# A change to a kernel

A Trainium2 kernel in raw Bass. Each change is traced through the code before it is run; then its result is given, and at the end why.

## The inputs

From the reference program:

~~~python
kernel_name = 'mk_gnn_resnorm_d2_gnn_r32_80f83f'
~~~

The reference program's inputs, by name, type and shape:

~~~text
x: float32 [3125, 16]
src: int32 [100000]
dst: int32 [100000]
edge_attr_8: float32 [100000, 8]
node_vec1: float32 [3125, 1]
L0_gnn_W_msg_tp: float32 [16, 8, 16]
L0_gnn_W_msg_lin: float32 [16, 16]
L0_gnn_W_upd_tp: float32 [16, 16, 16]
L0_gnn_W_upd_lin: float32 [16, 16]
L1_gnn_W1: float32 [64, 32]
L1_gnn_b1: float32 [64]
L1_gnn_W2: float32 [16, 64]
L1_gnn_b2: float32 [16]
~~~

## The kernel

This version passes the check below. Parts that the changes do not touch are left out, as marked.

~~~python
from contextlib import ExitStack
import concourse.bass as bass
from concourse import mybir
ALU = mybir.AluOpType
ACT = mybir.ActivationFunctionType
F32 = mybir.dt.float32
BF16 = mybir.dt.bfloat16
I16 = mybir.dt.int16
I32 = mybir.dt.int32
AX = mybir.AxisListType.X
EP = 125
CH = 16
Q = 4
QC = CH // Q
P = 128
NB = 5
NA = 5
BLOCKS = NA * NB
WIN = 2
PADB = 32
LEAD = 6
STEPS = 4
PARTS = 3
NORM_EPS = 1e-5
DEG_FLOOR = 1e-5
UNIT_FLOOR = 1e-12
def bcast(ap, shape):
    return ap.broadcast_to(list(shape))
class Chain:
    def __init__(self, eng, sem, per_step=0):
        self.eng, self.sem, self.per, self.base, self.k = eng, sem, per_step, 0, 0
    def step(self, s):
        assert self.k in (0, self.per)
        self.base, self.k = s * self.per, 0
    def link(self, ins):
        self.k += 1
        ins.then_inc(self.sem, 1)
        self.eng.wait_ge(self.sem, self.base + self.k)
def run_tiles(eng, tiles, front, back):
    for s in range(3):
        front(s, s % 2)
        if s:
            back(s - 1, (s - 1) % 2)
    with eng.Fori(3, tiles - 2, 2) as i:
        front(i, 1)
        back(i - 1, 0)
        front(i + 1, 0)
        back(i, 1)
    front(tiles - 1, 1)
    back(tiles - 2, 0)
    back(tiles - 1, 1)
def run_steps(eng, tiles, step, depth):
    for t in range(LEAD):
        step(t, t)
    with eng.Fori(LEAD, tiles - STEPS + 1, STEPS) as i:
        for u in range(STEPS):
            step(i + u, LEAD + u)
    for t in range(tiles, tiles + depth):
        step(t, t)
def landed(s, k, dmas, slots=2):
    return s * (16 // slots * dmas) + (16 - 16 // slots * k) * dmas
def live(t, j, tiles):
    return -1 if isinstance(t, int) and not 0 <= t - j < tiles else 0
def early(s, n):
    return isinstance(s, int) and s < n
def gnn_resnorm_kernel(nc, x, src, dst, dst_flat, edge_attr, w_msg_tp, w_msg_lin, w_upd_tp, w_upd_lin,
                       w1_t, b1, w2_t, b2, out):
    N, D = x.shape
    E = dst_flat.shape[0]
    DE = edge_attr.shape[2] // CH
    HID = b1.shape[0]
    S = E // (EP * CH)
    C = S * CH
    FULLB, TAIL = N // P, N % P
    KM = D * DE
    MW = PARTS * D + 2
    TE = EP * CH
    RW = D + 1
    HALF = CH // 2
    UPD = (BLOCKS + 1) // 2
    GW = NA * MW
    YW = PARTS * D
    YG = NA * YW
    NT = NB * P
    assert S * EP * CH == E and S % 2 == 0 and (S - LEAD) % STEPS == 0 and KM == P and BLOCKS * P >= N and 2 * HID == P
    with ExitStack() as ctx:
        def sb(name, shape, dt=F32):
            return ctx.enter_context(nc.sbuf_tensor(name, shape, dt))
        def ps(name, shape):
            return ctx.enter_context(nc.psum_tensor(name, shape, F32))
        def sem(name):
            return ctx.enter_context(nc.semaphore(name))
        table_s = nc.dram_tensor("table_s", (BLOCKS * P, 2 * D), F32, kind="Internal").ap()
        dst16 = nc.dram_tensor("dst16", (E,), I16, kind="Internal").ap()
        table_d = nc.dram_tensor("table_d", (BLOCKS * P, 2 * D), F32, kind="Internal").ap()
# ... lines 96 to 147 left out
        base = sb("base", [1, S])
        near_row = sb("near_row", [1, S])
        base_i = sb("base_i", [1, S], I32)
        near = sb("near", [1, 1])
# ... lines 152 to 277 left out
        N_WEIGHT_DMAS = 2 + 16 + 3 + 2 + 2 + 2
# ... lines 279 to 284 left out
            def load_attr(s, k):
                sp.dma_start(attr[:, k].rearrange("p c j -> p (c j)"),
                             edge_attr[bass.ds(s, 1)].rearrange("o p f -> (o p) f")).then_inc(attr_in[k], 16)
# ... lines 288 to 308 left out
            def load_dst(s, k, landed_in):
                sp.dma_start(dst_all[:, k, :],
                             bcast(dst16.rearrange("(s e) -> s e", s=S)[bass.ds(s, 1), :], (P, TE))).then_inc(landed_in[k], 16)
# ... lines 312 to 344 left out
        def _(pool):
# ... lines 346 to 349 left out
            def hold(signal, count):
                pool.wait_ge(signal, count)
                pool.sem_inc(pool_held, 1)
            def gather(rows, table, which, k, c, signal):
                nc.gpsimd.indirect_dma_start(
                    rows, None, table, bass.IndirectOffsetOnAxis(ap=idx_now[:, k, which, c:c + 1], axis=0)
                ).then_inc(signal, 16)
            def place_indices(which, s, k, copied, count):
                nc.gpsimd.tensor_copy(idx_now[:, k, which, :],
                                      idx[which][:, bass.ds(s * CH, CH)]).then_inc(copied, 1)
                hold(copied, count)
            def first_rows(s, k):
                if not early(s, 2):
                    hold(outer_made, s - 1)
                place_indices(1, s, k, idx_placed, s + 1)
                for c in range(CH):
                    gather(xj[:, k, c, :], x, 1, k, c, rows_in[k])
            def second_rows(s, k):
                if not early(s, 2):
                    hold(msg2_made, s - 1)
                place_indices(0, s, k, idx2_placed, s * 2 + 1)
                place_indices(1, s, k, idx2_placed, s * 2 + 2)
                for c in range(CH):
                    gather(gath[:, k, c, 0:2, :].rearrange("p a d -> p (a d)"), table_s, 0, k, c, rows2_in[k])
                    gather(gath[:, k, c, 2:4, :].rearrange("p a d -> p (a d)"), table_d, 1, k, c, rows2_in[k])
            def source_rows(s, r):
                if not early(s, 4):
                    hold(msg2_made, s - 3)
                place_indices(0, s, r, idx2_placed, s + 1)
                for c in range(CH):
                    gather(gath[:, r, c, 0:2, :].rearrange("p a d -> p (a d)"), table_s, 0, r, c, near_rows[r])
# ... lines 381 to 402 left out
        def _(pe):
            T = nc.tensor
            def clear_acc(done):
                for bank in range(3):
                    ins = T.matmul(acc[:, bank, :], zeros[:, 0:P], zeros[:], start=True, stop=False,
                                   skip_group_check=True)
                ins.then_inc(done, 1)
            def find_windows():
                pe.wait_ge(ends_dve, 1)
                T.transpose(tp[0:2 * S, 0, 0:EP], ends[:].rearrange("p t s -> p (t s)"),
                            ident[0:EP, 0:EP]).then_inc(ends_pe, 1)
                pe.wait_ge(ends_dve, 2)
                T.transpose(tp[0:1, 1, 0:2 * S], end_col[:], ident[0:2 * S, 0:2 * S]).then_inc(ends_pe, 1)
                pe.wait_ge(ends_dve, 3)
                row = base_row[:].rearrange("p s w -> p (s w)")
                T.matmul(mm[:, 0, 0:S * WIN], ones_row[:], row, start=True, stop=True)
                T.transpose(mm[0:S * WIN, 1, 0:1], row, ident[0:1, 0:1]).then_inc(ends_pe, 1)
            def turn(s, k, q):
                if q == 0:
                    pe.wait_ge(outer_made, s + 1)
                if not (early(s, 1) and q < 2):
                    pe.wait_ge(turned_out, s * Q + q - 1)
                for j in range(QC):
                    ins = T.transpose(tp[:, q % 2, j * EP:(j + 1) * EP],
                                      outer[:, k, q * QC + j].rearrange("p i j -> p (i j)"), ident[0:EP, 0:EP])
                ins.then_inc(turned_pe, 1)
            def messages(s, k, q, slot):
                pe.wait_ge(turned_out, s * Q + q + 1)
                if q == 0 and not early(s, 1 + slot):
                    pe.wait_ge(msg_made, s - slot)
                for j in range(QC):
                    c = q * QC + j
                    ins = T.matmul(mm[0:EP, k * slot, c * D:(c + 1) * D], outer_t[:, q % 2, j * EP:(j + 1) * EP],
                                   w_msg[:], start=True, stop=True)
                ins.then_inc(msg_pe, 1)
# ... lines 438 to 452 left out
            def add_sources(s, k, chunks, products, made, onehots, done):
# ... lines 454 to 457 left out
                for c in chunks:
                    for b in range(NB):
                        ins = T.matmul(acc[:, b // 2, (b % 2) * width:(b % 2) * width + width],
                                       hots[:, k, c, b * P:(b + 1) * P],
                                       products[:, k, c].rearrange("p a m -> p (a m)"),
                                       start=False, stop=False, skip_group_check=True)
                if chunks.stop == CH and done is not None:
                    ins.then_inc(done, 1)
            def near_first(t, r):
                def turn_if(q):
                    if 0 <= live(t, 1, S):
                        turn(t - 1, (r - 1) % 2, q)
                def msg_if(q):
                    if 0 <= live(t, 1, S):
                        messages(t - 1, (r - 1) % 2, q, 0)
                def pick_if(half):
                    if 0 <= live(t, 0, S):
                        pick(t, r % 2, half, ((mm[:, 1, :], vv)[half], 2), PARTS * D, hot_t_made, win_tab_made,
                             picked_out, picked_pe)
                def add_if(first, last):
                    if 0 <= live(t, 3, S):
                        add_sources(t - 3, (r - 3) % 2, range(first, last), prod, prod_made, hots_made, scattered)
# ... lines 480 to 499 left out
            def near_second(t, r):
# ... lines 501 to 515 left out
                def hidden(q):
                    if live(t, 1, S) < 0:
                        return
                    pe.wait_ge(xt_out, s * Q + q + 1)
                    if not (early(s, 1) and q == 0):
                        pe.wait_ge(h_out, s * Q + q)
                    T.matmul(mm[:, 0, 0:QC * EP], w1[:], x_t[:, q % 2, 0:QC * EP],
                             start=True, stop=True).then_inc(h_pe, 1)
                def vectors(q):
                    if live(t, 1, S) < 0:
                        return
                    pe.wait_ge(h_out, s * Q + q + 1)
                    if q == 0 and not early(s, 1):
                        pe.wait_ge(v_out, s)
                    for j in range(QC):
                        c = q * QC + j
                        ins = T.matmul(vv[0:EP, c * 2 * D:(c + 1) * 2 * D], h[:, q % 2, j * EP:(j + 1) * EP],
                                       w2[:], start=True, stop=True)
                    ins.then_inc(v_pe, 1)
                def pick2(half):
                    if 0 <= live(t, 0, S):
                        pick(t, r % 2, half, (tp[:, 1, :], 1), PARTS * RW, hot_t2_made, win_tab2_made,
                             picked2_out, picked2_pe)
                def add(first, last):
                    if live(t, 3, S) < 0:
                        return
                    s3, k3 = t - 3, (r - 3) % 2
                    add_sources(s3, k3, range(first, last), prod2, prod2_made, hots2_made, None)
                    if first == 0 and not early(s3, 1):
                        pe.wait_ge(wtile_out, s3)
# ... lines 546 to 574 left out
            def front(s, k):
                for q in range(Q):
                    turn(s, k, q)
                    if q >= 1:
                        messages(s, k, q - 1, 1)
                messages(s, k, Q - 1, 1)
# ... lines 581 to 597 left out
                def turn2(q):
                    if not (early(s, 1) and q < 2):
                        pe.wait_ge(xt_out, s * Q + q - 1)
                    for j in range(QC):
                        ins = T.transpose(tp[0:2 * D, q % 2, j * EP:(j + 1) * EP],
                                          gath[:, k, q * QC + j, 1:3, :].rearrange("p a d -> p (a d)"),
                                          ident[0:EP, 0:EP])
                    ins.then_inc(xt_pe, 1)
                def hidden(q):
                    pe.wait_ge(xt_out, s * Q + q + 1)
                    if not (early(s, 1) and q < 2):
                        pe.wait_ge(h_out, s * Q + q - 1)
                    T.matmul(mm[:, q % 2, 0:QC * EP], w1[:], x_t[:, q % 2, 0:QC * EP],
                             start=True, stop=True).then_inc(h_pe, 1)
                def vectors(q):
                    pe.wait_ge(h_out, s * Q + q + 1)
                    if q == 0 and not early(s, 1):
                        pe.wait_ge(v_out, s)
                    for j in range(QC):
                        c = q * QC + j
                        ins = T.matmul(vv[0:EP, c * 2 * D:(c + 1) * 2 * D], h[:, q % 2, j * EP:(j + 1) * EP],
                                       w2[:], start=True, stop=True)
                    ins.then_inc(v_pe, 1)
# ... lines 621 to 632 left out
            def back2(s, k):
                for w in range(2):
                    pe.wait_ge(prod2_made, 2 * s + w + 1)
                    for c in range(CH):
                        pe.wait_ge(hot2_made, (2 * s + w) * CH + c + 1)
                        for b in range(NB):
                            ins = T.matmul(acc[:, b // 2, (b % 2) * YG:(b % 2) * YG + YG],
                                           hot[:, c % 4, b * P:(b + 1) * P],
                                           prod2[:, w, c].rearrange("p a m -> p (a m)"),
                                           start=False, stop=False, skip_group_check=True)
                        ins.then_inc(hot2_used, 1)
            def turn_and_apply(source, weights, ready, first):
                pe.wait_ge(node_dve, ready)
                for g in range(4):
                    ins = T.transpose(tp[:, 0, g * P:(g + 1) * P],
                                      source[:, g * 8:(g + 1) * 8, :].rearrange("p g d -> p (g d)"), ident[:])
                ins.then_inc(node_pe, 1)
                pe.wait_ge(node_act, first)
                for g in range(4):
                    ins = T.matmul(mm[:, 0, g * P:(g + 1) * P], turned[:, 0, g * P:(g + 1) * P], weights[:],
                                   start=True, stop=True)
                ins.then_inc(node_pe, 1)
            def upd_turn(n):
                if n >= 2:
                    pe.wait_ge(node_act, n)
                last = min(2, BLOCKS - 2 * n)
                for j in range(last * 2):
                    ins = T.transpose(tp[:, n % 2, j * P:(j + 1) * P],
                                      nouter[:, 2 * n + j // 2, (j % 2) * 8:(j % 2) * 8 + 8, :]
                                      .rearrange("p i h -> p (i h)"), ident[:])
                ins.then_inc(node_pe, 1)
            def upd_apply(n):
                pe.wait_ge(node_act, n + 2)
                for j in range(min(2, BLOCKS - 2 * n)):
                    blk = 2 * n + j
                    for half in range(2):
                        ins = T.matmul(mm[:, 1, blk * D:(blk + 1) * D],
                                       turned[:, n % 2, (2 * j + half) * P:(2 * j + half + 1) * P],
                                       w_upd[:, half, :], start=(half == 0), stop=(half == 1))
                ins.then_inc(node_pe, 1)
            def node_update():
                turn_and_apply(agg, bd_msg, 1, 1)
                pe.wait_ge(node_dve, 2)
                upd_turn(0)
                for n in range(1, UPD):
                    upd_turn(n)
                    upd_apply(n - 1)
                upd_apply(UPD - 1)
                turn_and_apply(aggl, bd_upd, 3, UPD + 3)
                pe.wait_ge(sums_out, 3)
                clear_acc(acc2_zero)
            def mark(done):
                T.matmul(vv[0:2, 0:2], zeros[:, 0:2], zeros[:, 0:2], start=True, stop=True).then_inc(done, 1)
# ... lines 686 to 693 left out
                mark(acc_done)
                pe.wait_ge(cnt_out, 1)
                T.transpose(tp[0:S * WIN, 1, 0:P], counts[:].rearrange("p s w -> p (s w)"), ident[:]).then_inc(cnt_pe, 1)
                pe.wait_ge(cnt_out, 2)
                T.matmul(tp[:, 1, 0:BLOCKS], counts_t[:], select[:], start=True, stop=True).then_inc(cnt_pe, 1)
                node_update()
                run_steps(pe, S, near_second, 3)
                mark(acc2_done)
            with pe.Else():
                run_tiles(pe, S, front, back)
                mark(acc_done)
                node_update()
                run_tiles(pe, S, front2, back2)
                mark(acc2_done)
        @block.scalar
        def _(act):
            A = nc.scalar
            def out_messages(s, k, slot):
                for q in range(Q):
                    act.wait_ge(turned_pe, s * Q + q + 1)
                    if not (early(s, 1) and q < 2):
                        act.wait_ge(msg_pe, s * Q + q - 1)
                    A.activation(outer_t[:, q % 2, 0:QC * EP], tp[:, q % 2, 0:QC * EP], ACT.Copy).then_inc(turned_out, 1)
                act.wait_ge(msg_pe, s * Q + Q)
                if not early(s, 2):
                    act.wait_ge(part_made, s - 1)
                A.activation(msg[:, k].rearrange("p c t d -> p (c t d)")[:, 0:CH * D],
                             mm[0:EP, k * slot, 0:CH * D], ACT.Silu,
                             scale=float(KM) ** -0.5).then_inc(msg_made, 1)
            def place_window(s, k, width, picked, made):
                if not early(s, 2):
                    act.wait_ge(picked, 2 * (s - 1))
                first = act.value_load(base_i[0:1, bass.ds(s, 1)], min_val=0, max_val=BLOCKS - 1)
                A.activation(win_tab[:, k, :, 0:width],
                             rows_tab[:].rearrange("p b t r -> p b (t r)")[:, bass.ds(first, WIN), 0:width],
                             ACT.Copy).then_inc(made, 1)
            def copy_picked(s, banks, width, pe_sem, out_sem):
                for half in range(2):
                    act.wait_ge(pe_sem, 2 * s + half + 1)
                    if half == 0 and not early(s, 1):
                        act.wait_ge(rows_made if width == PARTS * RW else xj_made, s)
                    A.activation(picked[:].rearrange("p c t r -> p (c t r)")[:, half * HALF * width:(half + 1) * HALF * width],
                                 banks[half][0:EP, 0:HALF * width], ACT.Copy).then_inc(out_sem, 1)
            def near_first(t, r):
                if 0 <= live(t, 0, S):
                    place_window(t, r % 2, PARTS * D, picked_pe, win_tab_made)
                if 0 <= live(t, 1, S):
                    out_messages(t - 1, (r - 1) % 2, 0)
                if 0 <= live(t, 0, S):
                    copy_picked(t, (mm[:, 1, :], vv), PARTS * D, picked_pe, picked_out)
                    act.wait_ge(hot_t_made, WIN * (t + 1))
                    for w in range(WIN):
                        if not (early(t, 1) and w == 0):
                            act.wait_ge(counted, WIN * t + w)
                        A.activation(count_junk, hot_t[:, r % 2, w, :], ACT.Copy,
                                     accum_out=counts[:, bass.ds(t, 1), w]).then_inc(counted, 1)
            def near_second(t, r):
                s = t - 1
                def copy(q):
                    act.wait_ge(xt_pe, s * Q + q + 1)
                    if not (early(s, 1) and q < 2):
                        act.wait_ge(h_pe, s * Q + q - 1)
                    A.activation(x_t[:, q % 2, 0:QC * EP], tp[0:2 * D, 0, 0:QC * EP], ACT.Copy).then_inc(xt_out, 1)
                def relu(q):
                    act.wait_ge(h_pe, s * Q + q + 1)
                    if not (early(s, 1) and q < 2):
                        act.wait_ge(v_pe, s * Q + q - 1)
                    A.activation(h[:, q % 2, 0:QC * EP], mm[:, 0, 0:QC * EP], ACT.Relu,
                                 bias=bias1[:, 0:1]).then_inc(h_out, 1)
                if 0 <= live(t, 0, S):
                    place_window(t, r % 2, PARTS * RW, picked2_pe, win_tab2_made)
                if 0 <= live(t, 1, S):
                    for q in range(Q):
                        copy(q)
                        relu(q)
                if 0 <= live(t, 0, S):
                    copy_picked(t, (tp[:, 1, :], tp[:, 1, :]), PARTS * RW, picked2_pe, picked2_out)
                if 0 <= live(t, 3, S):
                    act.wait_ge(scattered2, t - 3 + 1)
                    if not early(t - 3, 1):
                        act.wait_ge(wsum_added, t - 3)
                    A.activation(wtile[:], mm[:, 1, 0:WIN * YW], ACT.Copy).then_inc(wtile_out, 1)
            def front2(s, k):
                def copy(q):
                    act.wait_ge(xt_pe, s * Q + q + 1)
                    if not (early(s, 1) and q < 2):
                        act.wait_ge(h_pe, s * Q + q - 1)
                    A.activation(x_t[:, q % 2, 0:QC * EP], tp[0:2 * D, q % 2, 0:QC * EP], ACT.Copy).then_inc(xt_out, 1)
                def relu(q):
                    act.wait_ge(h_pe, s * Q + q + 1)
                    if not (early(s, 1) and q < 2):
                        act.wait_ge(v_pe, s * Q + q - 1)
                    A.activation(h[:, q % 2, 0:QC * EP], mm[:, q % 2, 0:QC * EP], ACT.Relu,
                                 bias=bias1[:, 0:1]).then_inc(h_out, 1)
                copy(0)
                copy(1)
                relu(0)
                copy(2)
                relu(1)
                copy(3)
                relu(2)
                relu(3)
            def out_messages_two(s, k):
                out_messages(s, k, 1)
            def none(s, k):
                pass
            def copy_sums(done, out_sem):
                act.wait_ge(done, 1)
                for bank in range(3):
                    A.activation(sums[:, bank, :], acc[:, bank, :], ACT.Copy).then_inc(out_sem, 1)
            def give_root(value):
                A.activation(root[:], value[:], ACT.Sqrt).then_inc(root_given, 1)
            def node_update():
                act.wait_ge(node_dve, 1)
                give_root(deg)
                act.wait_ge(node_pe, 1)
                A.activation(turned[:, 0, :], tp[:, 0, :], ACT.Copy).then_inc(node_act, 1)
                for n in range(UPD):
                    act.wait_ge(node_pe, 3 + (0 if n == 0 else 2 * n - 1))
                    if n >= 2:
                        act.wait_ge(node_pe, 3 + 2 * (n - 1))
                    w = min(4, 2 * (BLOCKS - 2 * n)) * P
                    A.activation(turned[:, n % 2, 0:w], tp[:, n % 2, 0:w], ACT.Copy).then_inc(node_act, 1)
                act.wait_ge(node_pe, 2 + 2 * UPD)
                A.activation(aggl[:, 0:BLOCKS, :].rearrange("p b d -> p (b d)"), mm[:, 1, 0:BLOCKS * D], ACT.Silu,
                             scale=float(D * D) ** -0.5).then_inc(node_act, 1)
                act.wait_ge(node_pe, 3 + 2 * UPD)
                A.activation(turned[:, 0, :], tp[:, 0, :], ACT.Copy).then_inc(node_act, 1)
                act.wait_ge(root_asked, 1)
                give_root(stat)
            act.wait_ge(near_known, 1)
            is_near = act.value_load(near_i[0:1, 0:1], min_val=0, max_val=1)
            with act.If(is_near == 1):
                act.wait_ge(tab_made, 1)
                run_steps(act, S, near_first, 3)
                copy_sums(acc_done, sums_out)
                act.wait_ge(cnt_pe, 1)
                A.activation(counts_t[:], tp[0:S * WIN, 1, 0:P], ACT.Copy).then_inc(cnt_out, 1)
                node_update()
                act.wait_ge(tab_made, 2)
                run_steps(act, S, near_second, 3)
                copy_sums(acc2_done, sums2_out)
            with act.Else():
                run_tiles(act, S, out_messages_two, none)
                copy_sums(acc_done, sums_out)
                node_update()
                run_tiles(act, S, front2, none)
                copy_sums(acc2_done, sums2_out)
            act.wait_ge(root_asked, 2)
            give_root(stat)
        @block.vector
        def _(dve):
            V = nc.vector
            ch = Chain(dve, setup)
            link = ch.link
            V.memset(zeros[:], 0.0)
            V.memset(xn[:], 0.0)
            V.memset(agg[:], 0.0)
            V.memset(aggl[:], 0.0)
            V.memset(bd_msg[:], 0.0)
            V.memset(bd_upd[:], 0.0)
            V.memset(w2[:], 0.0)
            V.memset(ones_row[:], 1.0)
            V.memset(rows_tab[:], 0.0)
            link(V.memset(parts[:], 1.0))
            dve.wait_ge(iota_made, 3)
            link(V.tensor_copy(part_id[:], iota_p[:]))
            link(V.tensor_scalar(ident[:], iota_n[:, 0:P], part_id[:, 0:1], None, ALU.is_equal))
            V.tensor_scalar(part_id[:], part_id[:], 1.0, None, ALU.mult).then_inc(consts_ready, 1)
            dve.wait_ge(consts_ready, 1)
            dve.wait_ge(idx_in, 48)
            V.tensor_copy(dst_short[:], dst_int).then_inc(dst16_made, 1)
            def place(which):
                link(V.tensor_copy(fidx, idx[which][:]))
                link(V.tensor_scalar(span, fidx, float(NT), None, ALU.is_ge))
                for a in range(2, NA):
                    link(V.scalar_tensor_tensor(out=span, in0=fidx, scalar=float(NT * a), in1=span,
                                                op0=ALU.is_ge, op1=ALU.add))
                link(V.scalar_tensor_tensor(out=within[which][:], in0=span, scalar=-float(NT), in1=fidx,
                                            op0=ALU.mult, op1=ALU.add))
                for twice in range(2):
                    ins = V.tensor_tensor(in_span[which][:, :, :, twice],
                                          bcast(iota_n[0:EP, 0:NA].unsqueeze(1), (EP, C, NA)),
                                          bcast(span.unsqueeze(2), (EP, C, NA)), ALU.is_equal)
                link(ins)
            link(V.tensor_copy(fidx, idx[1][:]))
            tiles_of = fidx.rearrange("p (s c) -> p s c", c=CH)
            link(V.tensor_reduce(ends[:, 0, :], tiles_of, AX, ALU.min))
            link(V.tensor_reduce(ends[:, 1, :], tiles_of, AX, ALU.max))
            V.tensor_scalar(ends[:, 1, :], ends[:, 1, :], -1.0, None, ALU.mult).then_inc(ends_dve, 1)
            dve.wait_ge(ends_pe, 1)
            V.tensor_reduce(end_col[:], tp[0:2 * S, 0, 0:EP], AX, ALU.min).then_inc(ends_dve, 1)
            dve.wait_ge(ends_pe, 2)
            link(V.tensor_copy(end_row[:].rearrange("p t s -> p (t s)"), tp[0:1, 1, 0:2 * S]))
            link(V.tensor_tensor(passed, bcast(end_row[:, 0, :].unsqueeze(2), (1, S, BLOCKS - 1)),
                                 bcast(block_start[:].unsqueeze(1), (1, S, BLOCKS - 1)), ALU.is_ge))
            link(V.tensor_reduce(base[:], passed, AX, ALU.add))
            link(V.tensor_copy(base_i[:], base[:]))
            link(V.scalar_tensor_tensor(out=near_row[:], in0=base[:], scalar=float(P), in1=end_row[:, 1, :],
                                        op0=ALU.mult, op1=ALU.add))
            link(V.tensor_scalar(near_row[:], near_row[:], -float(WIN * P), None, ALU.is_gt))
            link(V.tensor_reduce(near[:], near_row[:], AX, ALU.min))
            for w in range(WIN):
                ins = V.tensor_scalar(base_row[:, :, w], base[:], float(w), None, ALU.add)
            ins.then_inc(ends_dve, 1)
            dve.wait_ge(ends_dve, 3)
            V.tensor_copy(near_i[:], near[:]).then_inc(near_known, 1)
            dve.wait_ge(ends_pe, 3)
            link(V.tensor_scalar(window[:].rearrange("p s w -> p (s w)"), mm[:, 0, 0:S * WIN], float(P), None,
                                 ALU.mult))
            link(V.tensor_tensor(within[1][:].rearrange("p (s c) -> p s c", c=CH), tiles_of,
                                 bcast(window[0:EP, :, 0].unsqueeze(2), (EP, S, CH)), ALU.subtract))
            link(V.tensor_scalar(window[:].rearrange("p s w -> p (s w)"), window[:].rearrange("p s w -> p (s w)"),
                                 part_id[:, 0:1], None, ALU.add))
            link(V.tensor_copy(base_col[:], mm[0:S * WIN, 1, 0:1]))
            link(V.tensor_scalar(select[:], iota_n[0:S * WIN, 0:BLOCKS], base_col[:, 0:1], None, ALU.is_equal))
            place(0)
            schain = Chain(dve, split_chain, 4)
            wchain = Chain(dve, split2_chain, 5)
            nch = Chain(dve, node_chain)
            nl = nch.link
            def split_messages(s, k):
                schain.step(s)
                dve.wait_ge(msg_made, s + 1)
                m = msg[:, k].rearrange("p c t d -> p (c t d)")[:, 0:CH * D].rearrange("p (c d) -> p c d", c=CH)
                rst = rest[:].rearrange("p c t d -> p (c t d)")[:, 0:CH * D].rearrange("p (c d) -> p c d", c=CH)
                if not early(s, 1):
                    dve.wait_ge(prod_made, s)
                schain.link(V.tensor_copy(parts[:, :, 0:D], m))
                schain.link(V.tensor_tensor(rst, m, parts[:, :, 0:D], ALU.subtract))
                schain.link(V.tensor_copy(parts[:, :, D:2 * D], rst))
                schain.link(V.tensor_tensor(rst, rst, parts[:, :, D:2 * D], ALU.subtract))
                V.tensor_copy(parts[:, :, 2 * D:3 * D], rst).then_inc(part_made, 1)
                dve.wait_ge(part_made, s + 1)
            def spread(target, which, s, source, width):
                full = (EP, CH, NA, width // 2, 2)
                return V.tensor_tensor(
                    target.rearrange("p c a (m t) -> p c a m t", t=2),
                    bcast(source.rearrange("p c (m t) -> p c m t", t=2).unsqueeze(2), full),
                    bcast(in_span[which][:, bass.ds(s * CH, CH), :, :].unsqueeze(3), full), ALU.mult)
            def make_outer(s, k):
                if not early(s, 2):
                    dve.wait_ge(turned_pe, (s - 1) * Q)
                V.tensor_tensor(outer[:, k], bcast(xj[:, k].unsqueeze(3), (EP, CH, D, DE)),
                                bcast(attr[:, k].unsqueeze(2), (EP, CH, D, DE)), ALU.mult).then_inc(outer_made, 1)
            def turned_onehots(s, k, arrived, picked, made):
                dve.wait_ge(arrived[k], landed(s, k, 1))
                if not early(s, 2):
                    dve.wait_ge(picked, 2 * (s - 1))
                    if made is hot_t_made:
                        dve.wait_ge(counted, WIN * (s - 1))
                for w in range(WIN):
                    V.tensor_scalar(hot_t[:, k, w, :], dst_all[:, k, :], window[:, bass.ds(s, 1), w], None,
                                    ALU.is_equal).then_inc(made, 1)
            def source_onehots(s, k, made):
                for c in range(CH):
                    ins = V.tensor_scalar(hots[:, k, c, :], iota_n[0:EP, :], within[0][:, bass.ds(s * CH + c, 1)],
                                          None, ALU.is_equal)
                ins.then_inc(made, 1)
            xchain = Chain(dve, xj_chain, 1)
            rchain = Chain(dve, rows_chain, 3)
            def near_first(t, r):
                if 0 <= live(t, 1, S):
                    s, k = t - 1, (r - 1) % 2
                    xchain.step(s)
                    dve.wait_ge(attr_in[k], landed(s, k, 1))
                    dve.wait_ge(picked_out, 2 * (s + 1))
                    p = picked[:].rearrange("p c t r -> p (c t r)")[:, 0:CH * PARTS * D].rearrange(
                        "p (c t d) -> p c t d", c=CH, t=PARTS)
                    if not early(s, 2):
                        dve.wait_ge(outer_made, s - 1)
                    xchain.link(V.tensor_tensor(xj[:, k], p[:, :, 0, :], p[:, :, 1, :], ALU.add))
                    V.tensor_tensor(xj[:, k], xj[:, k], p[:, :, 2, :], ALU.add).then_inc(xj_made, 1)
                    dve.wait_ge(xj_made, s + 1)
                    make_outer(s, k)
                if 0 <= live(t, 0, S):
                    turned_onehots(t, r % 2, dst_in, picked_pe, hot_t_made)
                if 0 <= live(t, 2, S):
                    s, k = t - 2, (r - 2) % 2
                    split_messages(s, k)
                    if not early(s, 2):
                        dve.wait_ge(scattered, s - 1)
                    spread(prod[:, k], 0, s, parts[:], MW).then_inc(prod_made, 1)
                    source_onehots(s, k, hots_made)
            full = (EP, CH, 2, D)
            hchain = Chain(dve, house_chain, 13)
            def take_vectors(s):
                V.tensor_tensor(v, vv[0:EP, :].rearrange("p (c t d) -> p c t d", c=CH, t=2),
                                bcast(bias2[:].unsqueeze(1), full), ALU.add).then_inc(v_out, 1)
                dve.wait_ge(v_out, s + 1)
            def reflect(s, k, slot):
                hchain.step(s)
                lk = hchain.link
                z = gath[:, slot][:, :, 0:4:3, :]
                m = msg[:, k]
                lk(V.tensor_tensor(sq[:], v, v, ALU.mult))
                lk(V.tensor_reduce(rnorm[:], sq[:], AX, ALU.add))
                lk(V.tensor_scalar(rnorm[:], rnorm[:], UNIT_FLOOR ** 2, 0.5, ALU.max, ALU.mult))
                lk(V.reciprocal(rnorm[:], rnorm[:]))
                lk(V.tensor_tensor(sq[:], v, z, ALU.mult))
                lk(V.tensor_reduce(scal[:], sq[:], AX, ALU.add))
                lk(V.tensor_tensor(scal[:], scal[:], rnorm[:], ALU.mult))
                lk(V.tensor_tensor(sq[:], v, bcast(scal[:].unsqueeze(3), full), ALU.mult))
                lk(V.tensor_tensor(t1[:], z, sq[:], ALU.subtract))
                for w in range(2):
                    ins = V.tensor_tensor(sq[:, :, w, :], v[:, :, w, :], t1[:, :, 1 - w, :], ALU.mult)
                lk(ins)
                lk(V.tensor_reduce(scal[:], sq[:], AX, ALU.add))
                lk(V.tensor_tensor(scal[:], scal[:], rnorm[:], ALU.mult))
                lk(V.tensor_tensor(sq[:], v, bcast(scal[:].unsqueeze(3), full), ALU.mult))
                for w in range(2):
                    ins = V.tensor_tensor(m[:, :, w, :], t1[:, :, 1 - w, :], sq[:, :, w, :], ALU.subtract)
                ins.then_inc(msg2_made, 1)
                dve.wait_ge(msg2_made, s + 1)
            def split_both(s, k):
                wchain.step(s)
                lk = wchain.link
                m = msg[:, k]
                def part(i):
                    return parts2[:, k, :, :, i * D:(i + 1) * D].rearrange("p w c d -> p c w d")
                lk(V.tensor_copy(part(0), m))
                lk(V.tensor_tensor(rest[:], m, part(0), ALU.subtract))
                lk(V.tensor_copy(part(1), rest[:]))
                lk(V.tensor_tensor(rest[:], rest[:], part(1), ALU.subtract))
                lk(V.tensor_copy(part(2), rest[:]))
            def near_second(t, r):
                if 0 <= live(t, 2, S):
                    dve.wait_ge(v_pe, (t - 2 + 1) * Q)
                    take_vectors(t - 2)
                if 0 <= live(t, 1, S):
                    s, slot = t - 1, (r - 1) % 4
                    rchain.step(s)
                    dve.wait_ge(picked2_out, 2 * (s + 1))
                    if not early(s, 4):
                        dve.wait_ge(msg2_made, s - 3)
                    x_d = gath[:, slot, :, 2, :]
                    rchain.link(V.tensor_tensor(picked[:, :, 0, :], picked[:, :, 0, :], picked[:, :, 1, :], ALU.add))
                    V.tensor_tensor(dis_e[:].unsqueeze(2), picked[:, :, 0, D:RW], picked[:, :, 2, D:RW], ALU.add)
                    rchain.link(V.tensor_tensor(x_d, picked[:, :, 0, 0:D], picked[:, :, 2, 0:D], ALU.add))
                    rchain.link(V.tensor_tensor(gath[:, slot, :, 3, :], x_d, bcast(dis_e[:].unsqueeze(2), (EP, CH, D)),
                                                ALU.mult))
                    V.tensor_copy(stat[0:1, 0:1], stat[0:1, 0:1]).then_inc(rows_made, 1)
                if 0 <= live(t, 0, S):
                    turned_onehots(t, r % 2, dst2_in, picked2_pe, hot_t2_made)
                if 0 <= live(t, 4, S):
                    s = t - 4
                    dve.wait_ge(wtile_out, s + 1)
                    first = dve.value_load(base_i[0:1, bass.ds(s, 1)], min_val=0, max_val=BLOCKS - 1)
                    there = wsum[:, bass.ds(first, WIN), :]
                    V.tensor_tensor(there, there, wtile[:].rearrange("p (w m) -> p w m", w=WIN),
                                    ALU.add).then_inc(wsum_added, 1)
                if 0 <= live(t, 2, S):
                    s, k = t - 2, (r - 2) % 2
                    dve.wait_ge(near_rows[(r - 2) % 4], landed(s, (r - 2) % 4, CH, 4))
                    reflect(s, k, (r - 2) % 4)
                    if not early(s, 2):
                        dve.wait_ge(scattered2, s - 1)
                    split_both(s, k)
                    spread(prod2[:, k], 0, s, parts2[:, k, 0], YW).then_inc(prod2_made, 1)
                    for c in range(CH):
                        V.tensor_scalar(win_hot[:, k, c, :], iota_n[0:EP, 0:WIN * P],
                                        within[1][:, bass.ds(s * CH + c, 1)], None, ALU.is_equal)
                    source_onehots(s, k, hots2_made)
            def front(s, k):
                dve.wait_ge(attr_in[k], landed(s, k, 1))
                dve.wait_ge(rows_in[k], landed(s, k, CH))
                make_outer(s, k)
            def back(s, k):
                split_messages(s, k)
                if not early(s, 2):
                    dve.wait_ge(hot_used, (s - 1) * CH)
                spread(prod[:, k], 0, s, parts[:], MW).then_inc(prod_made, 1)
                for c in range(CH):
                    if not (early(s, 1) and c < 4):
                        dve.wait_ge(hot_used, s * CH + c - 3)
                    V.tensor_scalar(dhot[:, c % 4, :], iota_n[0:EP, :], within[1][:, bass.ds(s * CH + c, 1)], None,
                                    ALU.is_equal)
                    V.tensor_scalar(hot[:, c % 4, :], iota_n[0:EP, :], within[0][:, bass.ds(s * CH + c, 1)], None,
                                    ALU.is_equal).then_inc(hot_made, 1)
            def nothing(s, k):
                pass
            def back2(s, k):
                dve.wait_ge(v_pe, (s + 1) * Q)
                take_vectors(s)
                dve.wait_ge(rows2_in[k], landed(s, k, 2 * CH))
                reflect(s, k, k)
                split_both(s, k)
                for w in range(2):
                    if not early(s, 1):
                        dve.wait_ge(hot2_used, (2 * s + w - 1) * CH)
                    spread(prod2[:, w], w, s, parts2[:, k, w], YW).then_inc(prod2_made, 1)
                    for c in range(CH):
                        if not (early(s, 1) and w == 0 and c < 4):
                            dve.wait_ge(hot2_used, (2 * s + w) * CH + c - 3)
                        V.tensor_scalar(hot[:, c % 4, :], iota_n[0:EP, :], within[w][:, bass.ds(s * CH + c, 1)], None,
                                        ALU.is_equal).then_inc(hot2_made, 1)
            def sum_parts(target, width):
                for b in range(NB):
                    cols = sums[:, b // 2, (b % 2) * NA * width:(b % 2 + 1) * NA * width].rearrange(
                        "p (a m) -> p a m", a=NA)
                    at = target[:, b:BLOCKS:NB, :]
                    nl(V.tensor_tensor(at, cols[:, :, 0:D], cols[:, :, D:2 * D], ALU.add))
                    nl(V.tensor_tensor(at, at, cols[:, :, 2 * D:3 * D], ALU.add))
            def inverse_root(value, target, turn):
                dve.wait_ge(root_given, turn)
                nl(V.reciprocal(target, root[:]))
                nl(V.tensor_tensor(newton[:], target, target, ALU.mult))
                nl(V.tensor_tensor(newton[:], newton[:], value, ALU.mult))
                nl(V.tensor_scalar(newton[:], newton[:], -0.5, 1.5, ALU.mult, ALU.add))
                nl(V.tensor_tensor(target, target, newton[:], ALU.mult))
            b3 = (P, BLOCKS, D)
            def layernorm(values, scratch, target, turn):
                nl(V.tensor_reduce(stat[:], values[:], AX, ALU.add))
                nl(V.tensor_scalar(stat[:], stat[:], 1.0 / D, None, ALU.mult))
                nl(V.tensor_tensor(values[:], values[:], bcast(stat[:].unsqueeze(2), b3), ALU.subtract))
                nl(V.tensor_tensor(scratch[:], values[:], values[:], ALU.mult))
                nl(V.tensor_reduce(stat[:], scratch[:], AX, ALU.add))
                V.tensor_scalar(stat[:], stat[:], 1.0 / D, NORM_EPS, ALU.mult, ALU.add).then_inc(root_asked, 1)
                dve.wait_ge(root_asked, turn - 1)
                inverse_root(stat[:], inv[:], turn)
                nl(V.tensor_tensor(target, values[:], bcast(inv[:].unsqueeze(2), b3), ALU.mult))
            def make_table(source, col, count):
                left = tmp2[:, :, 0:count]
                tab = rows_tab[:, 0:BLOCKS]
                nl(V.tensor_copy(tab[:, :, 0, col:col + count], source))
                nl(V.tensor_tensor(left, source, tab[:, :, 0, col:col + count], ALU.subtract))
                nl(V.tensor_copy(tab[:, :, 1, col:col + count], left))
                nl(V.tensor_tensor(left, left, tab[:, :, 1, col:col + count], ALU.subtract))
                nl(V.tensor_copy(tab[:, :, 2, col:col + count], left))
            def node_update(in_degree):
                dve.wait_ge(sums_out, 3)
                sum_parts(agg, MW)
                for b in range(NB):
                    cols = sums[:, b // 2, (b % 2) * GW:(b % 2 + 1) * GW].rearrange("p (a m) -> p a m", a=NA)
                    nl(V.tensor_tensor(deg[:, b:BLOCKS:NB].unsqueeze(2), cols[:, :, PARTS * D:PARTS * D + 1],
                                       in_degree(b), ALU.add))
                V.tensor_scalar(deg[:], deg[:], DEG_FLOOR, None, ALU.max).then_inc(node_dve, 1)
                dve.wait_ge(node_dve, 1)
                inverse_root(deg[:], dis[:], 1)
                dve.wait_ge(node_pe, 2)
                nl(V.tensor_scalar(aggl[:].rearrange("p b d -> p (b d)"), mm[:, 0, :], float(D) ** -0.5, None,
                                   ALU.mult))
                V.tensor_tensor(nouter, bcast(xn[:].unsqueeze(3), (P, BLOCKS, D, D)),
                                bcast(aggl[:, 0:BLOCKS, :].unsqueeze(2), (P, BLOCKS, D, D)),
                                ALU.mult).then_inc(node_dve, 1)
                dve.wait_ge(node_act, 2 + UPD)
                V.tensor_copy(stat[:], deg[:]).then_inc(node_dve, 1)
                dve.wait_ge(node_pe, 4 + 2 * UPD)
                nl(V.tensor_scalar(tmp[:].rearrange("p b d -> p (b d)"), mm[:, 0, 0:BLOCKS * D], float(D) ** -0.5,
                                   None, ALU.mult))
                nl(V.scalar_tensor_tensor(out=tmp[:], in0=xn[:], scalar=2.0, in1=tmp[:], op0=ALU.mult, op1=ALU.add))
                layernorm(tmp, tmp2, x1[:], 2)
                nl(V.tensor_copy(xz[:, :, D:2 * D], x1[:]))
                nl(V.tensor_tensor(xz[:, :, 0:D], x1[:], bcast(dis[:].unsqueeze(2), b3), ALU.mult))
                V.tensor_copy(xz[:, :, 2 * D:3 * D], xz[:, :, 0:D]).then_inc(table_ready, 1)
            def finish(extra):
                dve.wait_ge(sums2_out, 3)
                sum_parts(tmp2, YW)
                if extra:
                    for i in range(PARTS):
                        nl(V.tensor_tensor(tmp2[:], tmp2[:], wsum[:, 0:BLOCKS, i * D:(i + 1) * D], ALU.add))
                nl(V.tensor_tensor(tmp2[:], tmp2[:], bcast(dis[:].unsqueeze(2), b3), ALU.mult))
                nl(V.tensor_tensor(tmp2[:], tmp2[:], x1[:], ALU.add))
                nl(V.tensor_scalar(tmp2[:], tmp2[:], 0.0, None, ALU.max))
                nl(V.tensor_tensor(tmp[:], tmp2[:], x1[:], ALU.add))
                layernorm(tmp, tmp2, tmp[:], 3)
                V.tensor_copy(stat[:], deg[:]).then_inc(out_ready, 1)
            is_near = dve.value_load(near_i[0:1, 0:1], min_val=0, max_val=1)
            dve.wait_ge(nodes_in, 32)
            with dve.If(is_near == 1):
                tab = rows_tab[:].rearrange("p b t r -> p b (t r)")[:, 0:BLOCKS]
                nl(V.tensor_copy(tab[:, :, 0:D], xn[:]))
                nl(V.tensor_tensor(tmp2[:], xn[:], tab[:, :, 0:D], ALU.subtract))
                nl(V.tensor_copy(tab[:, :, D:2 * D], tmp2[:]))
                nl(V.tensor_tensor(tmp2[:], tmp2[:], tab[:, :, D:2 * D], ALU.subtract))
                V.tensor_copy(tab[:, :, 2 * D:3 * D], tmp2[:]).then_inc(tab_made, 1)
                run_steps(dve, S, near_first, 2)
                dve.wait_ge(counted, WIN * S)
                V.memset(wsum[:], 0.0).then_inc(cnt_out, 1)
                dve.wait_ge(cnt_out, 2)
                dve.wait_ge(cnt_pe, 2)
                node_update(lambda b: tp[:, 1, b:BLOCKS:NB].unsqueeze(2))
                make_table(x1[:], 0, D)
                make_table(dis[:].unsqueeze(2), D, 1)
                V.tensor_copy(stat[:], deg[:]).then_inc(tab_made, 1)
                run_steps(dve, S, near_second, 4)
                finish(True)
            with dve.Else():
                place(1)
                run_tiles(dve, S, front, back)
                node_update(lambda b: sums[:, 2, GW + b * NA:GW + (b + 1) * NA].unsqueeze(2))
                run_tiles(dve, S, nothing, back2)
                finish(False)
_INS = [("x", "x"), ("src", "src"), ("dst", "dst"), ("dst", "dst_flat"), ("edge_attr_8", "edge_attr"),
        ("L0_gnn_W_msg_tp", "w_msg_tp"), ("L0_gnn_W_msg_lin", "w_msg_lin"),
        ("L0_gnn_W_upd_tp", "w_upd_tp"), ("L0_gnn_W_upd_lin", "w_upd_lin"),
        ("L1_gnn_W1", "w1_t"), ("L1_gnn_b1", "b1"), ("L1_gnn_W2", "w2_t"), ("L1_gnn_b2", "b2")]
def kernel(**inputs):
    import numpy as np
    import concourse.bacc as bacc
    from concourse.bass_utils import run_bass_kernel_spmd
    nc = bacc.Bacc("TRN2", target_bir_lowering=False, num_devices=1)
    arrays, args = {}, []
    for given, name in _INS:
        a = np.asarray(inputs[given])
        if name in ("w1_t", "w2_t"):
            a = a.T
        elif name in ("src", "dst"):
            a = a.reshape(-1, EP).T
        elif name == "edge_attr":
            a = a.reshape(-1, CH, EP, a.shape[1]).transpose(0, 2, 1, 3).reshape(-1, EP, CH * a.shape[1])
        a = np.ascontiguousarray(a)
        arrays[name] = a
        args.append(nc.dram_tensor(name, a.shape, mybir.dt.from_np(a.dtype), kind="ExternalInput").ap())
    shape = inputs["x"].shape
    args.append(nc.dram_tensor("out", shape, F32, kind="ExternalOutput").ap())
    gnn_resnorm_kernel(nc, *args)
    r = run_bass_kernel_spmd(nc, [arrays], core_ids=[0])
    return r.results[0]["out"]
~~~

## The check

Each version is built for the chip and then run in the instruction-level simulator with its race detector on. The run must end, and the outputs must be finite and agree with the reference within bounds. A version can fail by a data race, a semaphore race, a deadlock, NaN or inf, wrong values, a read of memory that it has not written, or a refusal by the build. The simulator fills memory that was never written with NaN and refuses most reads of bytes that still belong to an earlier tile.

## Change 1, to the kernel above

~~~diff
--- before.py
+++ after.py
@@ -891,7 +891,7 @@
             link(V.tensor_copy(base_i[:], base[:]))
             link(V.scalar_tensor_tensor(out=near_row[:], in0=base[:], scalar=float(P), in1=end_row[:, 1, :],
                                         op0=ALU.mult, op1=ALU.add))
-            link(V.tensor_scalar(near_row[:], near_row[:], -float(WIN * P), None, ALU.is_gt))
+            link(V.tensor_scalar(near_row[:], near_row[:], -float(WIN * P), None, ALU.is_lt))
             link(V.tensor_reduce(near[:], near_row[:], AX, ALU.min))
             for w in range(WIN):
                 ins = V.tensor_scalar(base_row[:, :, w], base[:], float(w), None, ALU.add)
@@ -1179,6 +1179,7 @@
                 run_steps(dve, S, near_second, 4)
                 finish(True)
             with dve.Else():
+                nch.k = 0
                 place(1)
                 run_tiles(dve, S, front, back)
                 node_update(lambda b: sums[:, 2, GW + b * NA:GW + (b + 1) * NA].unsqueeze(2))
~~~

### Trace

1. Hunk one changes the comparison on `near_row` ([1, S], SBUF) from `is_gt` to `is_lt`; `near`, `near_i` and the branch choice follow from it. Hunk two sets the builder-side counter `nch.k = 0` at the head of the DVE `Else`; it touches the waits on `node_chain`. No buffer, bank or instruction is added.

2. What does the flag mean? `near_row = base*P + end_row[1]`, and `end_row[1]` is minus the tile maximum. Before: 1 when max < (base+2)*128. After: 1 only when max > (base+2)*128. Example: base 3 and max 600 gives 384-600 = -216; `> -256` gives 1 and `< -256` gives 0. `near` is the minimum over S tiles.

3. Which branch did the passing version take? Both bodies are traced in Python, so without the reset `nch.k` enters `Else` holding all links of the `If` (4 splits, `node_update`, two `make_table`, `finish`). At run time `node_chain` would be 0 there, so the first `nl` in `sum_parts` would wait for dozens and see 1. A far run before the change could not end. It passed, so all its flags were 1. Every new flag is therefore 0, `near_i` is 0, and the engines whose branches are printed take `Else`.

4. Is zero the right reset value? `nch` is made after `place(0)`, and no `nl` is traced before `with dve.If`. On entry to `Else` the semaphore is 0, and `base` stays 0. First link: k=1, wait 1. Nothing after the `Else` uses `nl`. The counter is exact.

5. Do other chains carry stale state? `ch` is not used inside the `If`, so `place(1)` continues `setup` consistently. `schain.step(s)` sets base s*4, with four links in `split_messages`. `wchain` has five links in `split_both`. `hchain` has thirteen in `reflect`, counting each two-way loop once. The asserts see k equal to `per` after the near trace, then reset. `xchain` and `rchain` are near only.

6. `place(1)` overwrites `within[1]`, which held window offsets, with the index modulo 640, and writes `in_span[1]`. Both precede `back`, and the final link is waited. `back2` reads `within[w]` and `in_span[w]` for w=0,1, so both names are written. Whether `fidx` or `span` overlays a gathered buffer lies in left-out lines.

7. Pass one, by hand. Pool `first_rows(0,0)` sends 16 gathers, raising `rows_in[0]` by 256; `landed(0,0,16)` = 256. s=1,k=1: 128+128 = 256. s=2,k=0: 256+256 = 512. All are full counts, as the Trainium skill's DMA page requires of a completion wait. Reusing `xj` at s=2 holds `outer_made` 1, which is tile 0's product.

8. Could pass one lock up? For tile 0, PE `turn(0)` waits only for `outer_made` 1 and `turn(1)` adds no wait; `turn(2)` wants `turned_out` 1, given by ACT q=0. ACT q=2 wants `msg_pe` 1, from `messages(0)` placed before `turn(2)`. It proceeds. `mm` bank k is rewritten at s=2 only after `msg_made` 1. DVE `back(s)` reuses `prod[:,k]` after `hot_used` (s-1)*16, the end of tile s-2. `run_tiles` covers i=3,5,...,S-3, then S-1, since S is even.

9. Between passes: ACT reads `acc` after `acc_done`; DVE waits `sums_out` 3, as does PE before clearing. The degree uses `sums[:, 2, GW + ...]`; with D=16 by `BLOCKS*D` and widths here, columns 250 to 274 lie outside b=4's 0 to 249. Who accumulates them is in the left-out part of `back`. Root turns 1, 2, 3 match `give_root` calls.

10. Pass two: `xz` is [x·dis, x, x·dis], and gath rows 0:2 and 2:4 let `reflect` take 0 and 3. `rows2_in` first wait is `landed(0,0,32)` = 512 = 32*16. Reusing `gath` at s holds `msg2_made` s-1. `prod2[:,w]` waits `hot2_used` (2s+w-1)*16, exactly the end of its previous use. The ring of four at c=4, w=0, s=0 waits 1; at c=0, w=1 it waits 13, slot 0's last user. ACT copy(2) wants `h_pe` 1. PE `hidden` waits match bank q%2. Parts of `front2` and `turn2` scheduling are not printed.

11. `finish(False)` omits `wsum`, never filled here; the w=1 scatter goes into `acc` instead. The sums agree with the near method mathematically.

12. Forecast: the flip forces the general branch, and the reset removes the one builder-counter mismatch that would hang it. The riskiest access is the first `node_chain` wait in far `sum_parts`, closed by `nch.k = 0`. Remaining doubt rests on overlays and far-branch lines left out. A pass is expected.

Verdict before the run: it passes the check (chance of passing: 71 in 100).

### Result

The version passed the check.

## Why change 1 passed

A near version deadlocked:

~~~text
DeadlockException: Deadlock detected!
simulate(): machine quiescent with 57 timeline(s) still parked — deadlock:
  core 0 I-10259: parked on SemWait { wait: SyncWait { sync_type: semaphore, id: 168, ant_name: Some("node_dve"), wait_mode: sem_ge_imm, wait_value: Some(1), wait_reg: None }, receive_overhead_ns: 8 }
  core 0 I-1028: parked on SemWait { wait: SyncWait { sync_type: semaphore, id: 171, ant_name: Some("table_out"), wait_mode: sem_ge_imm, wait_value: Some(32), wait_reg: None }, receive_overhead_ns: 35 }
[cut]
~~~

From that version to this one:

~~~diff
--- before.py
+++ after.py
@@ -1180,4 +1180,5 @@
                 finish(True)
             with dve.Else():
+                nch.k = 0
                 place(1)
                 run_tiles(dve, S, front, back)
~~~

The flipped comparison makes the flag 0 for these inputs, so the engines run their `Else` bodies. The easiest thing to break there is the builder-side counter of `nch`. Python traces the `If` body first, and each `nl` there raises `self.k`. At run time the `If` is skipped, so `node_chain` is still 0. The near body makes 4 + 36 + 10 + 28 = 78 links (the splits, `node_update`, two `make_table`, `finish`).

Without `nch.k = 0`, the first link of the far `sum_parts` would increment the semaphore to 1 and wait for 79. `node_dve` is incremented only after those links, so every waiter on it stays parked. The near version's message shows this: one instruction is parked on `node_dve` at 1 and another on `table_out` at 32, which likely follows because `table_ready` is never raised. The message does not print the `node_chain` wait itself; the differing line identifies it.

With the reset, the first wait is for 1. `schain`, `wchain` and `hchain` need no such line, because `step` sets `base` and clears `k`; `ch` has no link inside the `If`. The rule comes from the code of `Chain.link` and the two branch bodies.

On a chip. No chip run of this version is shown, and a pass in the simulator leaves that open.

The trace in hindsight. The forecast was right. Steps 3 and 4 decided it: the stale count from the `If`, and zero as the true semaphore value on entering `Else`. "would wait for dozens and see 1" recounts to 79 against 1. One clause of step 5 is loose: the thirteen links of `reflect` count only the first two-way loop, since the second raises `msg2_made` and is not linked; the total of thirteen is right. Step 3 rested partly on an inference from the earlier pass, that the old run took the near branch; the near version's deadlock supports the mechanism. Steps 6, 9 and 10 left overlays, the degree accumulation and part of `front2` to left-out lines; the pass settles these for the simulator and these inputs only. Inputs whose tiles all reach beyond the window would now select the near body (not run).

To carry over. When a change makes the second of two runtime branches live, check each wait count kept in a Python object across both bodies: the skipped body has advanced the Python count but not the semaphore.
